# A change to a kernel

A Trainium2 kernel in raw Bass. Each change is traced through the code before it is run; then its result is given, and at the end why.

## The inputs

From the reference program:

~~~python
kernel_name = 'mk_gnn_resnorm_d4_gnn_r8_95ef42'
~~~

The reference program's inputs, by name, type and shape:

~~~text
x: float32 [12500, 128]
src: int32 [200000]
dst: int32 [200000]
edge_weight: float32 [200000]
L1_gnn_W_conv: float32 [128, 128]
L1_gnn_b_conv: float32 [128]
L1_gnn_gate_W: float32 [128, 64]
L1_gnn_gate_b: float32 [64]
L1_gnn_W1: float32 [64, 128, 256]
L1_gnn_b1: float32 [64, 256]
L1_gnn_W2: float32 [64, 256, 128]
L1_gnn_b2: float32 [64, 128]
L1_gnn_bn_gamma: float32 [128]
L1_gnn_bn_beta: float32 [128]
L3_gnn_W1: float32 [128, 128]
L3_gnn_b1: float32 [128]
L3_gnn_W2: float32 [128, 128]
L3_gnn_b2: float32 [128]
L3_gnn_Wres: float32 [128, 128]
L3_gnn_bres: float32 [128]
~~~

## The kernel

This version passes the check below. Parts that the changes do not touch are left out, as marked.

~~~python
from contextlib import ExitStack
import concourse.bass as bass
from concourse import mybir
N, D, E = 12500, 128, 200000
P = 128
NT = -(-N // P)
NPAD = NT * P
TB = 7
NB = NT // TB
BW = TB * P
LASTN = N - (NB - 1) * BW
KC = 4
GE = KC * P
NG = -(-E // GE)
# ... lines 15 to 21 left out
WIN = P
ACCW = NPAD + WIN
# ... lines 24 to 32 stand in the diff
assert NB * TB == NT and TURNS * SLOTS + 1 == NG and EREST % 64 == 0
def program(nc, x, src, dst, edge_weight, W_conv, b_conv, gate_W, gate_b, W1e, b1e, W2e, b2e,
            bn_gamma, bn_beta, W1, b1, W2, b2, Wres, bres, out):
    f32, bf16, i32, u32 = mybir.dt.float32, mybir.dt.bfloat16, mybir.dt.int32, mybir.dt.uint32
    ALU, ACT, AX = mybir.AluOpType, mybir.ActivationFunctionType, mybir.AxisListType
    ds = bass.ds
    ctx = ExitStack()
    with ctx:
        def sb(name, shape, dt=f32):
            return ctx.enter_context(nc.sbuf_tensor(name, shape, dt))
        def sem(name):
            return ctx.enter_context(nc.semaphore(name))
# ... lines 45 to 52 stand in the diff
        shared = sb("shared", [P, ACCW])
        work = sb("work", [P, 6272])
        src_t = sb("src_t", [P, NCOL], i32)
        rel_t = sb("rel_t", [P, NCOL])
        w_t = sb("w_t", [P, NCOL])
        base_row = sb("base_row", [1, NG], i32)
        extra_row = sb("extra_row", [1, NG], i32)
        any_extra = sb("any_extra", [1, 1], i32)
        idx = sb("idx", [P, SLOTS, KC], i32)
        ident = sb("ident", [P, P])
        iota = sb("iota", [P, P])
        iota_b = sb("iota_b", [P, P], bf16)
        before = sb("before", [P, P])
        ones = sb("ones", [P, P])
        zeros = sb("zeros", [P, T0W])
        small = sb("small", [P, 18, NT])
        w_gcn = sb("w_gcn", [P, D + NE])
        col = sb("col", [P, 8])
        bconv_bc = sb("bconv_bc", [P, D])
        gateb_bc = sb("gateb_bc", [P, NE])
        b1_t = sb("b1_t", [P, 2, NE])
        bn_mv = sb("bn_mv", [P, 4])
        bn_wide = sb("bn_wide", [P, 2, P])
        run = sb("run", [P, 2, NE])
        mv = sb("mv", [P, 2, TB, 2])
        sd = sb("sd", [P, 2, TB])
        def part(t, at, shape, dt=None):
            n = 1
            for m in shape:
                n *= m
            v = t[:, at:at + (n // 2 if dt is bf16 else n)]
            if dt is not None:
                v = v.bitcast(dt)
            names = "abcd"[:len(shape)]
            if len(shape) == 1:
                return v
            sizes = {c: m for c, m in zip(names[1:], shape[1:])}
            return v.rearrange(f"p ({' '.join(names)}) -> p {' '.join(names)}", **sizes)
# ... lines 91 to 97 left out
        send_row = part(w_t, 10 * NT + 2 * D + 12 * NB, (2, 2 * TB), i32)
# ... lines 99 to 118 left out
        cols = part(acc, at0 + P // 2, (2, 3, KC), bf16)
# ... lines 120 to 125 left out
        later = part(acc, at0, (2, KC))
        keep = part(acc, at0 + 2 * KC, (KC,))
# ... lines 128 to 141 stand in the diff
        rel_x = part(work, 6192, (KC,))
        idx_x = part(work, 6196, (KC,), i32)
        b1_rows = work[0:NE, 5376:5376 + DH]
        w_conv_t = part(work, 5376 + DH, (D,))
        gate_w = part(work, 5376 + DH + D, (NE,))
# ... lines 147 to 149 left out
        slot = part(work, 0, (7, TB, D))
# ... lines 151 to 164 left out
        pp = [ctx.enter_context(nc.psum_tensor(f"pp{n}", [P, 1024], f32)) for n in range(4)]
        win = [pp[0][:, 0:512], pp[0][:, 512:1024], pp[1][:, 0:512]]
# ... lines 167 to 182 left out
        prep = sem("prep")
        rel_ready, srcf_ready = sem("rel_ready"), sem("srcf_ready")
# ... lines 185 to 205 stand in the diff
        layer_done = sem("layer_done")
# ... lines 207 to 212 stand in the diff
        rstd_ready, stat_ready = sem("rstd_ready"), sem("stat_ready")
        tab_ready = sem("tab_ready")
# ... lines 215 to 218 left out
        buffers_zero = sem("buffers_zero")
        c_staged, c_up, c_new, c_kept = sem("c_staged"), sem("c_up"), sem("c_new"), sem("c_kept")
# ... lines 221 to 229 stand in the diff
        c_late = sem("c_late")
        n_prod, n_shift = sem("n_prod"), sem("n_shift")
# ... lines 232 to 235 left out
        e_bias_in = sem("e_bias_in")
        block = ctx.enter_context(nc.Block())
        def after(eng, s, n):
            if not isinstance(n, int) or n > 0:
                eng.wait_ge(s, n)
        def apart(eng, s, n):
            eng.wait_ge(s, n)
            eng.sem_inc(noted[eng.engine.name], 1)
# ... lines 244 to 260 left out
        def groups(eng, body, turns=TURNS, begin=None):
# ... lines 262 to 270 left out
        def rounds(eng, body, begin=None):
# ... lines 272 to 280 left out
        def extra_windows(eng, body, begin=None):
            for k in range(KC):
                eng.wait_ge(scattered[k], 16 * NG)
            flag = eng.value_load(any_extra[0:1, 0:1], min_val=0, max_val=NT)
            with eng.If(flag > 0):
                with eng.Fori(0, NG) as g:
                    n = eng.value_load(extra_row[0:1, ds(g, 1)], min_val=0, max_val=NT)
                    with eng.If(n > 0):
                        if begin:
# ... lines 290 to 301 stand in the diff
        STORES = NB // 2
        @block.sync
        def _(sp):
# ... lines 305 to 320 left out
            sp.dma_start(X[0:N - (NT - 1) * P, NT - 1, :], x[(NT - 1) * P:N, :]).then_inc(x_in, 16)
# ... lines 322 to 328 left out
            for n, g in enumerate((g_base, g_extra)):
                sp.dma_start(group_numbers[n, 0:(NQ - 1) * P].rearrange("(q p) -> p q", p=P),
                             g[:, 0:NQ - 1], allow_slow_non_contiguous=True).then_inc(numbers_out, 16)
                sp.dma_start(group_numbers[n, (NQ - 1) * P:NG].rearrange("(p a) -> p a", a=1),
                             g[0:GREST, NQ - 1:NQ], allow_slow_non_contiguous=True).then_inc(numbers_out, 16)
# ... lines 334 to 340 stand in the diff
                             tab0[:, s, :, :]).then_inc(table_stored0[s], 16)
            sp.wait_ge(pool_const, 1)
            sp.dma_start(table0[NPAD:NPAD + WIN, :], zeros[:, :]).then_inc(pad_zero, 16)
            batches(sp, store0)
            bases = {}
            def load_bases(turn):
                for s in range(SLOTS if not isinstance(turn, int) or turn < TURNS else 1):
                    bases[s] = sp.value_load(base_row[0:1, ds(turn * SLOTS + s, 1)], min_val=0, max_val=N - 1)
            def load_window(g, s, turn):
                after(sp, taken, g - 2)
                sp.dma_start(window0[:, s % 3, :], table0[ds(bases[s], WIN), :]).then_inc(window_in[s % 3], 16)
            def load_extra(g, j):
                first = sp.value_load(base_row[0:1, ds(g, 1)], min_val=0, max_val=N - 1)
                take(sp, z_go)
# ... lines 355 to 361 stand in the diff
            rounds(sp, load_window, load_bases)
# ... lines 363 to 370 left out
            def store_table(layer):
                view = tables[layer].rearrange("(t p) d -> p t d", p=P)
                def body(b, s, turn):
                    sp.wait_ge(tab_ready, (layer - 1) * NB + b + 1)
                    sp.dma_start(view[:, tiles(b), :], slot[:, 2 + s, :, :]).then_inc(tab_stored[s], 16)
                batches(sp, body)
            store_table(1)
# ... lines 378 to 409 stand in the diff
                sp.dma_start(tables[3].rearrange("(t p) d -> p t d", p=P)[:, tiles(b), :],
                             X[:, tiles(b), :]).then_inc(tab_stored[s], 16)
            batches(sp, store3)
            def load_rows(b, s):
                after(sp, r_up, b - 1)
                sp.dma_start(slot[:, s, :, :],
                             tables[3].rearrange("(t p) d -> p t d", p=P)[:, tiles(b), :]).then_inc(r_in[s], 16)
            def store_out(b, s):
                sp.wait_ge(x_ready, 3 * NB + b + 1)
                sp.dma_start(out[ds(b * BW, BW), :].rearrange("(t p) d -> p t d", p=P),
                             X[:, tiles(b), :]).then_inc(out_stored, 16)
# ... lines 421 to 433 left out
            sp.dma_start(out[b * BW:b * BW + (TB - 1) * P, :].rearrange("(t p) d -> p t d", p=P),
                         X[:, b * TB:NT - 1, :]).then_inc(out_stored, 16)
            sp.dma_start(out[(NT - 1) * P:N, :], X[0:N - (NT - 1) * P, NT - 1, :]).then_inc(out_stored, 16)
            sp.wait_ge(out_stored, 16 * (NB + 1))
        @block.gpsimd
        def _(pool):
            pool.memset(X[:, NT - 1, :], 0.0).then_inc(x_pad, 1)
# ... lines 441 to 465 left out
            def gather(layer):
# ... lines 467 to 470 left out
                def rows(s, chunks):
# ... lines 472 to 476 left out
                def body(g, s, turn):
                    apart(pool, idx_ready, (layer - 1) * NG + g + 1)
                    rows(s, KC)
# ... lines 480 to 498 left out
            def clear_sums(layer):
                def body(b, s, turn):
                    pool.wait_ge(y_ready, layer * NB + b + 1)
                    pool.tensor_copy(acc[:, ds(b * BW, BW)].rearrange("p (t d) -> p t d", d=D), blank).then_inc(cleared, 1)
                batches(pool, body)
            def add_rows(rows, picked, k, done):
                pool.indirect_dma_start(
                    out=sums0[k], out_offset=bass.IndirectOffsetOnAxis(ap=picked, axis=0), in_=rows, in_offset=None,
                    bounds_check=NPAD + P - 1, oob_is_err=True, compute_op=ALU.add).then_inc(done, 16)
# ... lines 508 to 520 left out
            def scatter_extra(g, j):
# ... lines 522 to 525 left out
                pool.sem_inc(z_done, 1)
            pool.wait_ge(sums_zero, 16 * KC)
# ... lines 528 to 532 left out
            def send(b, s, turn):
                apart(pool, c_route, b + 1)
                for j in range(TB):
                    for k in range(2):
                        pool.indirect_dma_start(
                            out=expert_in, out_offset=bass.IndirectOffsetOnAxis(ap=send_row[:, s, 2 * j + k:2 * j + k + 1], axis=0),
                            in_=slot[:, 2 + s, j, :], in_offset=None,
                            bounds_check=NE * CROWS - 1, oob_is_err=False).then_inc(sent[s], 16)
            batches(pool, send)
            def fetch(b, s, turn):
                apart(pool, k_idx, b + 1)
                for j in range(TB):
                    for k in range(2):
                        pool.indirect_dma_start(
# ... lines 547 to 554 stand in the diff
                pool.wait_ge(y_ready, NB + b - 1)
                pool.tensor_tensor(slot[:, 4 + s, :, :], X[:, tiles(b), :],
                                   bn_bc[:, 1, :].unsqueeze(1).to_broadcast([P, TB, D]), ALU.add).then_inc(n_shift, 1)
# ... lines 558 to 566 left out
            def residual(b, s, turn):
                pool.wait_ge(y_ready, 3 * NB + b - 1)
                pool.tensor_tensor(slot[:, 5 + s, :, :], X[:, tiles(b), :],
                                   bias_bc[:, :].unsqueeze(1).to_broadcast([P, TB, D]), ALU.add).then_inc(r_xb, 1)
            batches(pool, residual)
        @block.scalar
        def _(act):
            act.wait_ge(pool_const, 1)
            for k in range(KC):
                act.dma_start(sums0[k].rearrange("(t p) d -> p t d", p=P),
                              zeros[:, :].unsqueeze(1).to_broadcast([P, NT + 1, T0W])).then_inc(sums_zero, 16)
# ... lines 578 to 580 left out
            for q in range(NQ):
                m = P if q < NQ - 1 else GREST
                cols = slice(q * GE, q * GE + KC * m)
                act.wait_ge(src_up, q + 1)
                act.activation(src_t[:, cols].rearrange("p (g k) -> p k g", k=KC),
                               pp[3][:, 0:512].rearrange("p (k g) -> p k g", k=KC)[:, :, 0:m], ACT.Copy).then_inc(src_down, 1)
                act.wait_ge(w_up, q + 1)
                act.activation(w_t[:, cols].rearrange("p (g k) -> p k g", k=KC),
                               pp[3][:, 512:1024].rearrange("p (k g) -> p k g", k=KC)[:, :, 0:m], ACT.Copy).then_inc(w_down, 1)
            act.wait_ge(w_pe, 1)
            act.activation(w_conv_t[:, :], pp[1][:, 512:640], ACT.Copy).then_inc(w_act, 1)
            act.activation(b1_t[:, :, :], pp[1][:, 640:768].rearrange("p (h e) -> p h e", h=2), ACT.Copy).then_inc(w_act, 1)
            act.wait_ge(x_in, 16 * (NB + 1))
            act.wait_ge(x_pad, 1)
            def squares(b, s, turn):
                after(act, sq_summed, b - 1)
                act.activation(slot[:, 4 + s, :, :], X[:, tiles(b), :], ACT.Square).then_inc(sq_made, 1)
            batches(act, squares)
            act.wait_ge(sq_summed, NB)
            act.activation(small[:, 1, :], small[:, 0, :], ACT.Sqrt).then_inc(a_act, 1)
            act.wait_ge(a_dve, 1)
# ... lines 602 to 608 stand in the diff
            def weigh_rows(g, ws):
                act.copy(wrow[:, ws, :, T0W - 1].rearrange("p (a k) -> p a k", a=2), by_bank(picked_ps)[:, :, :, T0W - 1])
                for k in range(KC):
                    i = act.activation(wrow[:, ws, k, 0:T0W - 1], chunk_at(picked_ps, k)[:, 0:T0W - 1], ACT.Copy,
# ... lines 613 to 616 left out
            def weigh(g, s):
                act.wait_ge(taken, g + 1)
                after(act, combined, g - 1)
                weigh_rows(g, s % 2).then_inc(weighted, 1)
            def rows_by_source(g, s, turn):
# ... lines 622 to 625 left out
                act.wait_ge(combined, g + 1)
                keep_rows(s % 3).then_inc(rows_ready, 1)
            def rows_extra(g, j):
                take(act, z_taken)
                weigh_rows(g, 0).then_inc(z_weighted, 1)
                take(act, z_combined)
                keep_rows(0).then_inc(z_rows, 1)
# ... lines 633 to 637 left out
            def gather(layer):
# ... lines 639 to 641 left out
                def body(g, s, turn):
                    act.wait_ge(summed, (layer - 1) * NG + g + 1)
                    source_rows(g + SLOTS, s)
# ... lines 645 to 647 left out
            def deviation(layer):
                def body(b, s, turn):
                    act.wait_ge(mv_ready, layer * NB + b + 1)
                    act.activation(sd[:, s, :], mv[:, s, :, 1], ACT.Sqrt, bias=col[:, 4:5]).then_inc(sd_ready, 1)
# ... lines 652 to 662 left out
            def down(b, s, turn):
# ... lines 664 to 666 left out
                act.activation(slot[:, 4 + s, :, :], parts0[:, s, 0, :, 0:D], ACT.Square).then_inc(evacuated, 1)
# ... lines 668 to 679 left out
            def keep_new(b, s, turn):
                act.wait_ge(c_new, b + 1)
                act.activation(acc[:, ds(b * BW, BW)], slot_w[:, 2 + s, :], ACT.Copy).then_inc(c_kept, 1)
# ... lines 683 to 704 stand in the diff
            batches(act, keep_sum)
            act.wait_ge(bn_step, 1)
            act.activation(bn_mv[:, 2:3], bn_mv[:, 1:2], ACT.Sqrt, bias=col[:, 4:5]).then_inc(bn_sd, 1)
# ... lines 708 to 719 left out
            def hidden3(b, s, turn):
                act.wait_ge(r_up, b + 1)
                after(act, r_y, b - 1)
                act.activation(r_xt_sb[:, s, :], pp[0][:, 0:BW], ACT.Copy).then_inc(r_xt, 1)
                act.wait_ge(r_z, b + 1)
                act.activation(r_z_sb[:, s, :].rearrange("p (a n) -> p a n", a=2),
                               pp[1][:, :].rearrange("p (a n) -> p a n", a=2)[:, :, 0:BW // 2], ACT.Relu,
                               bias=col[:, 3:4]).then_inc(r_zt, 1)
            batches(act, hidden3, deviation(3))
        @block.tensor
        def _(pe):
# ... lines 731 to 812 left out
            def sums(layer):
# ... lines 814 to 818 left out
                def body(g, s, turn, chunks=KC):
                    pe.wait_ge(msg_in[s], msg_at(layer, s, turn) if chunks == KC else layer * USES[s])
                    after(pe, added, (layer - 1) * NG + g - 2)
                    pe.wait_ge(hot_ready, (layer - 1) * NG + g + 1)
                    window(s % 3, s, s % 3, chunks).then_inc(summed, 1)
# ... lines 824 to 827 left out
                with pe.If(flag > 0):
                    with pe.Fori(0, NG) as g:
                        n = pe.value_load(extra_row[0:1, ds(g, 1)], min_val=0, max_val=NT)
                        with pe.If(n > 0):
                            with pe.Fori(0, n):
                                pe.wait_ge(x_hot, 1)
                                pe.sem_clear(x_hot)
                                window(0, 0, 0, KC).then_inc(x_sum, 1)
# ... lines 836 to 845 left out
            def counts(b, s, turn):
                pe.wait_ge(c_hot, b + 1)
                after(pe, c_route, b - 1)
                for j in range(TB):
                    to = pp[1][:, s * 512 + j * NE:s * 512 + (j + 1) * NE]
                    pe.matmul(to, before[:, :], c_pick[:, s, j, :], start=True, stop=False)
                    for i in range(j):
                        pe.matmul(to, ones[:, :], c_pick[:, s, i, :], start=False, stop=False)
# ... lines 854 to 895 stand in the diff
                for j in range(TB):
                    i = pe.transpose(node_ps[s][:, j * P:(j + 1) * P], slot[:, 4 + s, j, :], ident[:, :])
# ... lines 898 to 900 left out
            for n in range(2):
                i = pe.matmul(pp[0][:, n * P:(n + 1) * P], bn_wide[:, n, :], ident[:, :], start=True, stop=True)
# ... lines 903 to 937 left out
        def _(dve):
# ... lines 939 to 973 left out
            def square_sums(b, s, turn):
                dve.wait_ge(sq_made, b + 1)
                dve.tensor_reduce(small[:, 0, tiles(b)], slot[:, 4 + s, :, :], AX.X, ALU.add).then_inc(sq_summed, 1)
# ... lines 977 to 983 left out
            dve.tensor_tensor(small[:, 4, :], small[:, 2, :], small[:, 3, :], ALU.mult).then_inc(a_dve, 1)
            dve.wait_ge(a_dve, 3)
            dve.tensor_tensor(small[:, 5, :], small[:, 4, :], small[:, 4, :], ALU.mult).then_inc(a_dve, 1)
            dve.wait_ge(a_dve, 4)
            dve.tensor_tensor(small[:, 5, :], small[:, 5, :], small[:, 0, :], ALU.mult).then_inc(a_dve, 1)
            dve.wait_ge(a_dve, 5)
            dve.tensor_scalar(small[:, 5, :], small[:, 5, :], -1.0, 1.0, ALU.mult, ALU.add).then_inc(a_dve, 1)
# ... lines 991 to 996 left out
            dve.tensor_scalar(small[:, 8, :], small[:, 6, :], 2.0, -1.0, ALU.mult, ALU.add).then_inc(a_dve, 1)
            dve.wait_ge(a_dve, 9)
            def table0_rows(b, s, turn):
                after(dve, table_stored0[s], 16 * turn)
                for j in range(TB):
                    dve.tensor_scalar(tab0[:, s, j, 0:D], X[:, b * TB + j, :], small[:, 7, ds(b * TB + j, 1)], None, ALU.mult)
# ... lines 1003 to 1006 left out
            dve.tensor_copy(bn_wide[:, 0, :], col[:, 0:1].to_broadcast([P, P])).then_inc(w_dve, 1)
# ... lines 1008 to 1021 stand in the diff
            dve.wait_ge(src_down, NQ)
            dve.wait_ge(rel_down, NQ + 1)
            dve.tensor_tensor(dst_n.rearrange("p (g k) -> p g k", k=KC), rel_t[:, :].rearrange("p (g k) -> p g k", k=KC),
                              base_bc.unsqueeze(2).to_broadcast([P, NG, KC]), ALU.add).then_inc(bits_ready, 1)
            dve.wait_ge(bits_ready, 1)
            shift = P.bit_length() - 1
# ... lines 1028 to 1041 left out
            dve.tensor_scalar(less_dump, src_t[:, :], col[:, 6:7], None, ALU.subtract).then_inc(bits_ready, 1)
# ... lines 1043 to 1077 left out
            def step(i):
# ... lines 1079 to 1097 left out
            def sums(layer):
# ... lines 1099 to 1109 left out
                def body(g, s, turn):
                    make_hot(g + 1, (s + 1) % SLOTS)
                    dve.wait_ge(summed, (layer - 1) * NG + g + 1)
                    after(dve, added, (layer - 1) * NG + g)
                    add_window(s % 3, bases[s]).then_inc(added, 1)
# ... lines 1115 to 1126 left out
                with dve.If(flag > 0):
                    with dve.Fori(0, NG) as g:
                        n = dve.value_load(extra_row[0:1, ds(g, 1)], min_val=0, max_val=NT)
                        with dve.If(n > 0):
# ... lines 1131 to 1137 left out
                            with dve.Fori(0, n) as j:
# ... lines 1139 to 1146 left out
                                at = nc.s_assert_within(first + WIN * (j + 1), WIN, N - 1,
# ... lines 1148 to 1152 left out
            def moments(layer, y):
                def body(b, s, turn):
                    dve.wait_ge(y_ready, layer * NB + b + 1)
                    for j in range(TB):
                        i = dve.bn_stats(stat[:, s, j, :], slot[:, y + s, j, :])
                    i.then_inc(stat_ready, 1)
                    apart(dve, stat_ready, layer * NB + b + 1)
                    for j in range(TB):
                        i = dve.bn_aggr(mv[:, s, j, :], stat[:, s, j, :])
                    i.then_inc(mv_ready, 1)
                return body
            def normal(layer, y):
                def body(b, s, turn):
                    dve.wait_ge(sd_ready, layer * NB + b + 1)
                    dve.reciprocal(sd[:, s, :], sd[:, s, :]).then_inc(rstd_ready, 1)
                    dve.wait_ge(rstd_ready, layer * NB + b + 1)
                    for j in range(TB):
                        i = dve.tensor_scalar(X[:, b * TB + j, :], slot[:, y + s, j, :], mv[:, s, j, 0:1], sd[:, s, j:j + 1],
                                              ALU.subtract, ALU.mult)
                    i.then_inc(x_ready, 1)
# ... lines 1173 to 1269 left out
            def place(b, s, turn):
                own = lambda n: dve.wait_ge(c_late, C_LATE * b + n)
                top, pos, valid, kept, row, prob = (c_small[:, s, n, :] for n in (2, 3, 4, 5, 6, 7))
# ... lines 1273 to 1288 left out
                dve.scalar_tensor_tensor(row, top, float(CROWS), pos, ALU.mult, ALU.add).then_inc(c_late, 1)
# ... lines 1290 to 1292 left out
                dve.tensor_tensor(kept, pos, valid, ALU.mult).then_inc(c_late, 1)
# ... lines 1294 to 1297 left out
                dve.tensor_tensor(by_node(send_row[:, s, :].rearrange("p (j k) -> p j k", k=2)), two(row),
# ... lines 1299 to 1302 left out
            dve.wait_ge(degree, 2)
# ... lines 1304 to 1332 stand in the diff
                dve.tensor_copy(fetch_row[:, s, :].rearrange("p (j k) -> p j k", k=2), pair_row[:, tiles(b), :]).then_inc(k_idx, 1)
# ... lines 1334 to 1358 left out
            dve.tensor_tensor(bn_mv[:, 3:4], bn_mv[:, 2:3], col[:, 1:2], ALU.mult).then_inc(bn_step, 1)
            dve.wait_ge(bn_step, 3)
            dve.tensor_tensor(bn_mv[:, 2:3], bn_mv[:, 0:1], bn_mv[:, 3:4], ALU.mult).then_inc(bn_step, 1)
            dve.wait_ge(bn_step, 4)
            dve.tensor_tensor(bn_mv[:, 2:3], col[:, 2:3], bn_mv[:, 2:3], ALU.subtract).then_inc(bn_step, 1)
# ... lines 1364 to 1426 left out
~~~

## The check

Each version is built for the chip and then run in the instruction-level simulator with its race detector on. The run must end, and the outputs must be finite and agree with the reference within bounds. A version can fail by a data race, a semaphore race, a deadlock, NaN or inf, wrong values, a read of memory that it has not written, or a refusal by the build. The simulator fills memory that was never written with NaN and refuses most reads of bytes that still belong to an earlier tile.

## Change 1, to the kernel above

~~~diff
--- before.py
+++ after.py
@@ -24,9 +24,14 @@
 T0W = D + 2
 NE, DH = 64, 256
 CAP = 2 * (-(-2 * N // NE))
-ET = 7
+ET = 8
 EP = -(-CAP // ET)
 CROWS = ET * EP
+UT = 4
+UROWS = UT * EP
+UPE = ET // UT
+QUAD = 4
+EROWS = NE * CROWS + QUAD * UROWS
 FAR = 1 << 20
 EPS_NORM, EPS_DEN, CLIP = 1e-15, 1e-10, 1.0 - 1e-07
 LN_EPS = BN_EPS = 1e-05
@@ -45,8 +50,8 @@
         table0 = nc.dram_tensor("table0", [NPAD + WIN, T0W], f32).ap()
         tables = [table0] + [nc.dram_tensor(f"table{n}", [NPAD, D], f32).ap() for n in (1, 2, 3)]
         sums0 = [nc.dram_tensor(f"sums0_{k}", [NPAD + P, T0W], f32).ap() for k in range(KC)]
-        expert_in = nc.dram_tensor("expert_in", [NE * CROWS, D], f32).ap()
-        expert_out = nc.dram_tensor("expert_out", [NE * CROWS, D], f32).ap()
+        expert_in = nc.dram_tensor("expert_in", [EROWS, D], f32).ap()
+        expert_out = nc.dram_tensor("expert_out", [EROWS, D], f32).ap()
         group_numbers = nc.dram_tensor("group_numbers", [2, NQ * P], i32).ap()
         X = sb("X", [P, NT, D])
         acc = sb("acc", [P, ACCW])
@@ -128,14 +133,26 @@
         unread = part(acc, at0 + 3 * KC, (KC, P))
         base_bc = part(acc, at0 + 3 * KC + GE, (NG,), i32)
         assert at0 + 3 * KC + GE + NG <= NPAD
-        e_rows = part(shared, 0, (2, ET, D))
-        e_rows_t = part(shared, 1792, (2, CROWS))
-        e_hid = part(shared, 3360, (2, 2, CROWS))
-        e_y = part(shared, 6496, (2, ET, D))
-        e_w1 = part(shared, 8288, (2, DH))
-        e_w2 = part(shared, 8800, (2, 2, D))
-        e_b2 = part(shared, 9312, (2, D))
-        e_bias = part(shared, 9568, (2, 2))
+        e_at = 0
+        def e_part(shape):
+            nonlocal e_at
+            n = 1
+            for m in shape:
+                n *= m
+            e_at += n
+            return part(shared, e_at - n, shape)
+        e_rows, e_y = e_part((QUAD, UT, D)), e_part((QUAD, UT, D))
+        e_w1, e_w2 = e_part((QUAD, DH)), e_part((QUAD, 2, D))
+        e_b2, e_bias = e_part((QUAD, D)), e_part((2, 2))
+        e_rows_t, e_hid = e_part((2, UROWS)), e_part((2, 2, UROWS))
+        assert e_at <= 10752
+        flat = lambda a, n: small[:, a:a + n, :].rearrange("p a t -> p (a t)")
+        u_one, u_n, u_incl, u_past, u_prod = (small[:, n, 0:NE] for n in (4, 5, 8, 9, 13))
+        u_nt = flat(6, 2)[0:NE, 0:P]
+        u_col = small[:, 14, 0:8]
+        u_quads = small[:, 15, 0:1].bitcast(i32)
+        unit_row = flat(10, 3)[0:1, 0:2 * P].bitcast(i32)
+        quads = small[0:1, 16, 0:1].bitcast(i32)
         msg = part(work, 0, (SLOTS, KC, D))
         rows0 = part(work, 0, (3, KC, T0W))
         hot = part(work, 4656, (3, KC, WIN))
@@ -185,21 +202,19 @@
         rel_up, src_up, w_up = sem("rel_up"), sem("src_up"), sem("w_up")
         rel_down, src_down, w_down = sem("rel_down"), sem("src_down"), sem("w_down")
         numbers_out, numbers_in = sem("numbers_out"), sem("numbers_in")
-        edges_ready = sem("edges_ready")
         sq_made, sq_summed = sem("sq_made"), sem("sq_summed")
         a_dve, a_act = sem("a_dve"), sem("a_act")
         row_made, table_stored0 = sem("row_made"), [sem("table_stored0_0"), sem("table_stored0_1")]
         idx_ready = sem("idx_ready")
         msg_in = [sem(f"msg_in{s}") for s in range(SLOTS)]
-        sums_zero, pad_zero, bases_in = sem("sums_zero"), sem("pad_zero"), sem("bases_in")
+        sums_zero, pad_zero = sem("sums_zero"), sem("pad_zero")
         cols_ready, spread, hot0_ready, route0 = sem("cols_ready"), sem("spread"), sem("hot0_ready"), sem("route0")
         window_in = [sem(f"window_in{s}") for s in range(3)]
         taken, weighted, combined, rows_ready = sem("taken"), sem("weighted"), sem("combined"), sem("rows_ready")
         scattered = [sem(f"scattered{k}") for k in range(KC)]
         sum_in = [sem("sum_in0"), sem("sum_in1")]
-        z_go, z_cols, z_spread, z_win, z_hot, z_taken, z_weighted, z_combined, z_rows, z_sent, z_done, z_step = (
-            sem(f"extra0_{n}") for n in ("go", "cols", "spread", "win", "hot", "taken", "weighted", "combined", "rows",
-                                         "sent", "done", "step"))
+        z_go, z_cols, z_win, z_taken, z_weighted, z_combined, z_rows = (
+            sem(f"extra0_{n}") for n in ("go", "cols", "win", "taken", "weighted", "combined", "rows"))
         hot_ready, hist_ready, route_step = sem("hot_ready"), sem("hist_ready"), sem("route_step")
         summed, hist_summed = sem("summed"), sem("hist_summed")
         added = sem("added")
@@ -207,6 +222,7 @@
         bits_ready = sem("bits_ready")
         degree, degree_sqrt = sem("degree"), sem("degree_sqrt")
         x_idx, x_msg, x_got, x_hot, x_sum, x_step = (sem(f"extra_{n}") for n in ("idx", "msg", "got", "hot", "sum", "step"))
+        z_sent, z_done, z_hot, z_spread, z_step = x_msg, x_got, x_hot, x_sum, x_step
         half_staged, staged, evacuated, reduced = sem("half_staged"), sem("staged"), sem("evacuated"), sem("reduced")
         b_dve, b_act = sem("b_dve"), sem("b_act")
         y_ready, mv_ready, sd_ready, x_ready = sem("y_ready"), sem("mv_ready"), sem("sd_ready"), sem("x_ready")
@@ -221,9 +237,10 @@
         c_scores, c_step, c_exp = sem("c_scores"), sem("c_step"), sem("c_exp")
         c_hot, c_cum, c_route = sem("c_hot"), sem("c_cum"), sem("c_route")
         sent = [sem("sent0"), sem("sent1")]
-        e_in = [sem("e_in0"), sem("e_in1")]
+        e_in = [sem(f"e_in{s}") for s in range(QUAD)]
         e_up, e_down, e_mm1, e_act, e_mm2, e_yup = (sem(f"e_{n}") for n in ("up", "down", "mm1", "act", "mm2", "yup"))
-        e_out = [sem("e_out0"), sem("e_out1")]
+        e_out = [sem(f"e_out{s}") for s in range(QUAD)]
+        u_pe, u_dve, units_ready = sem("u_pe"), sem("u_dve"), sem("units_ready")
         k_idx, k_half, k_sum, k_kept, k_up, k_stat = (sem(f"k_{n}") for n in ("idx", "half", "sum", "kept", "up", "stat"))
         k_in = [sem("k_in0"), sem("k_in1")]
         bn_step, bn_sd, bn_up, bn_done = sem("bn_step"), sem("bn_sd"), sem("bn_up"), sem("bn_done")
@@ -290,12 +307,24 @@
                             begin(g)
                         with eng.Fori(0, n) as j:
                             body(g, j)
+        def quads_of(eng, body, last=None):
+            eng.wait_ge(units_ready, 1)
+            further = eng.value_load(quads, min_val=0, max_val=NE * UPE // QUAD - 2)
+            for s in range(QUAD):
+                body(s, s, 0)
+            with eng.Fori(1, further + (1 if last else 2)) as q:
+                for s in range(QUAD):
+                    body(QUAD * q + s, s, q)
+            if last:
+                for s in range(QUAD):
+                    last(QUAD * further + QUAD + s, s, further + 1)
         def take(eng, s):
             eng.wait_ge(s, 16 if s is z_win else 1)
             eng.sem_clear(s)
         LAST = NG - 1
         PREP_STEPS = 5
         B_STEPS = (7, 11)
+        U_STEPS = 10
         BN_STEPS = 6
         USES = [TURNS * KC * 16 + (KLAST * 16 if s == 0 else 0) for s in range(SLOTS)]
         msg_at = lambda layer, s, turn: (layer - 1) * USES[s] + (turn + 1) * (KC * 16)
@@ -334,7 +363,7 @@
             sp.wait_ge(numbers_out, 64)
             sp.dma_start(base_row[:, :], group_numbers[0:1, 0:NG]).then_inc(numbers_in, 16)
             sp.dma_start(extra_row[:, :], group_numbers[1:2, 0:NG]).then_inc(numbers_in, 16)
-            sp.dma_start(base_bc, group_numbers[0:1, 0:NG].rearrange("a g -> (a g)").partition_broadcast(P)).then_inc(bases_in, 16)
+            sp.dma_start(base_bc, group_numbers[0:1, 0:NG].rearrange("a g -> (a g)").partition_broadcast(P)).then_inc(numbers_in, 16)
             def store0(b, s, turn):
                 sp.wait_ge(row_made, b + 1)
                 sp.dma_start(table0.rearrange("(t p) d -> p t d", p=P)[:, tiles(b), :],
@@ -355,7 +384,7 @@
                 at = nc.s_assert_within(first + WIN * (j + 1), WIN, N - 1,
                                         skip_runtime_bounds_check_because="no window begins beyond the group's last node")
                 sp.dma_start(window0[:, 0, :], table0[ds(at, WIN), :]).then_inc(z_win, 16)
-            sp.wait_ge(numbers_in, 32)
+            sp.wait_ge(numbers_in, 48)
             sp.wait_ge(pad_zero, 16)
             for n in range(2):
                 sp.wait_ge(table_stored0[n], 16 * (NB // 2))
@@ -378,32 +407,36 @@
             for to, of in ((w1_sb, W1), (w2_sb, W2), (wres_sb, Wres), (bias_bc, b2.partition_broadcast(P)),
                            (bres_bc, bres.partition_broadcast(P))):
                 sp.dma_start(to, of).then_inc(weights3_in, 16)
-            def expert_load(e, s):
-                after(sp, e_mm2, e - 1)
-                after(sp, e_yup, e - 1)
+            first_row = {}
+            def unit_load(u, s, q):
+                e = sp.value_load(unit_row[0:1, ds(u, 1)], min_val=0, max_val=NE - 1)
+                first_row[s] = sp.value_load(unit_row[0:1, ds(u + P, 1)], min_val=0, max_val=EROWS - UROWS)
+                after(sp, e_mm2, u - (QUAD - 1))
+                after(sp, e_yup, u - (QUAD - 1))
                 sp.dma_start(e_rows[0:EP, s, :, :],
-                             expert_in[ds(e * CROWS, CROWS), :].rearrange("(t p) d -> p t d", p=EP)).then_inc(e_in[s], 16)
+                             expert_in[ds(first_row[s], UROWS), :].rearrange("(t p) d -> p t d", p=EP)).then_inc(e_in[s], 16)
                 sp.dma_start(e_w1[:, s, :], W1e.rearrange("e p h -> p e h")[:, ds(e, 1), :]
                              .rearrange("p e h -> p (e h)")).then_inc(e_in[s], 16)
                 sp.dma_start(e_w2[:, s, :, :], W2e.rearrange("e (h p) d -> p (e h) d", p=P)[:, ds(e * 2, 2), :])\
                     .then_inc(e_in[s], 16)
                 sp.dma_start(e_b2[0:EP, s, :], b2e[ds(e, 1), :].rearrange("e d -> (e d)").partition_broadcast(EP))\
                     .then_inc(e_in[s], 16)
-            def expert_store(e, s):
-                sp.wait_ge(e_yup, e + 1)
-                sp.dma_start(expert_out[ds(e * CROWS, CROWS), :].rearrange("(t p) d -> p t d", p=EP),
+            def unit_store(u, s):
+                row = sp.value_load(unit_row[0:1, ds(u + P, 1)], min_val=0, max_val=EROWS - UROWS)
+                sp.wait_ge(e_yup, u + 1)
+                sp.dma_start(expert_out[ds(row, UROWS), :].rearrange("(t p) d -> p t d", p=EP),
                              e_y[0:EP, s, :, :]).then_inc(e_out[s], 16)
+            def unit_moves(u, s, q):
+                unit_load(u, s, q)
+                if not isinstance(u, int) or u >= 2:
+                    unit_store(u - 2, (s + 2) % QUAD)
             for s in range(2):
                 sp.wait_ge(sent[s], 16 * 2 * TB * (NB // 2))
-            expert_load(0, 0)
-            expert_load(1, 1)
-            expert_store(0, 0)
-            with sp.Fori(1, NE // 2) as i:
-                expert_load(2 * i, 0)
-                expert_store(2 * i - 1, 1)
-                expert_load(2 * i + 1, 1)
-                expert_store(2 * i, 0)
-            expert_store(NE - 1, 1)
+            def last_moves(u, s, q):
+                unit_moves(u, s, q)
+                if s >= QUAD - 2:
+                    unit_store(u, s)
+            quads_of(sp, unit_moves, last_moves)
             store_table(2)
             def store3(b, s, turn):
                 sp.wait_ge(x_ready, 2 * NB + b + 1)
@@ -547,8 +580,10 @@
                             out=slot[:, 2 * s + k, j, :], out_offset=None, in_=expert_out,
                             in_offset=bass.IndirectOffsetOnAxis(ap=fetch_row[:, s, 2 * j + k:2 * j + k + 1], axis=0),
                             bounds_check=NE * CROWS - 1, oob_is_err=False).then_inc(k_in[s], 16)
-            for s in range(2):
-                pool.wait_ge(e_out[s], 16 * (NE // 2))
+            pool.wait_ge(units_ready, 1)
+            further = pool.value_load(quads, min_val=0, max_val=NE * UPE // QUAD - 2)
+            for s in range(QUAD):
+                apart(pool, e_out[s], 16 * further + 32)
             batches(pool, fetch)
             pool.wait_ge(bn_done, 1)
             def shift(b, s, turn):
@@ -602,7 +637,7 @@
             act.activation(small[:, 2, :], small[:, 1, :], ACT.Tanh).then_inc(a_act, 1)
             def source_rows(g, s):
                 act.copy(idx[:, s, :], src_t[:, ds(g * KC, KC)]).then_inc(idx_ready, 1)
-            quarter = NE * ET // 4
+            quarter = EROWS // EP // 4
             for n in range(4):
                 rows = expert_in[n * quarter * EP:(n + 1) * quarter * EP, :].rearrange("(t p) d -> p t d", p=EP)
                 act.dma_start(rows, zeros[0:EP, 0:D].unsqueeze(1).to_broadcast([EP, quarter, D])).then_inc(buffers_zero, 16)
@@ -683,22 +718,18 @@
                 act.wait_ge(c_scores, b + 1)
                 act.activation(c_small[:, s, 1, 0:TB], c_small[:, s, 0, 0:TB], ACT.Exp).then_inc(c_exp, 1)
             batches(act, keep_new)
-            def hidden(e, s):
-                act.copy(e_bias[:, s, :], b1_t[:, :, ds(e, 1)].rearrange("p h e -> p (h e)")).then_inc(e_bias_in, 1)
-                act.wait_ge(e_bias_in, e + 1)
+            def hidden(u, s, q):
+                e = act.value_load(unit_row[0:1, ds(u, 1)], min_val=0, max_val=NE - 1)
+                half = s % 2
+                after(act, e_act, 2 * (u - 1))
+                act.copy(e_bias[:, half, :], b1_t[:, :, ds(e, 1)].rearrange("p h e -> p (h e)")).then_inc(e_bias_in, 1)
+                after(act, e_mm2, u - 1)
+                act.wait_ge(e_bias_in, u + 1)
                 for h in range(2):
-                    for n in range(2):
-                        act.wait_ge(e_mm1, 4 * e + 2 * h + n + 1)
-                        if h == n == 0:
-                            after(act, e_mm2, e - 1)
-                        half = slice(n * CROWS // 2, (n + 1) * CROWS // 2)
-                        act.activation(e_hid[:, s, h, half], pp[1 + h][:, n * 512:n * 512 + CROWS // 2], ACT.Gelu,
-                                       bias=e_bias[:, s, h:h + 1]).then_inc(e_act, 1)
-            hidden(0, 0)
-            hidden(1, 1)
-            with act.Fori(1, NE // 2) as i:
-                hidden(2 * i, 0)
-                hidden(2 * i + 1, 1)
+                    act.wait_ge(e_mm1, 2 * u + h + 1)
+                    act.activation(e_hid[:, half, h, :], pp[1 + half][:, h * 512:h * 512 + UROWS], ACT.Gelu,
+                                   bias=e_bias[:, half, h:h + 1]).then_inc(e_act, 1)
+            quads_of(act, hidden)
             def keep_sum(b, s, turn):
                 act.wait_ge(k_sum, b + 1)
                 act.activation(acc[:, ds(b * BW, BW)], slot_w[:, 4 + s, :], ACT.Copy).then_inc(k_kept, 1)
@@ -854,42 +885,47 @@
                     i = pe.matmul(to, ones[:, :], run[:, s, :], start=False, stop=True)
                 i.then_inc(c_cum, 1)
             batches(pe, product1, counts)
-            def turn_rows(e, s):
-                pe.wait_ge(e_in[s], 64 * (e // 2 + 1) if isinstance(e, int) else 32 * (e - s) + 64)
-                after(pe, e_down, e)
-                for j in range(ET):
-                    at = j // 4 * 512 + j % 4 * EP
-                    i = pe.transpose(pp[0][:, at:at + EP], e_rows[0:EP, s, j, :], ident[0:EP, 0:EP])
+            pe.wait_ge(c_step, 7 * NB)
+            pe.wait_ge(c_new, NB)
+            pe.matmul(pp[2][:, 0:NE], ones[:, :], run[:, NB % 2, :], start=True, stop=True).then_inc(u_pe, 1)
+            pe.wait_ge(u_dve, 2)
+            pe.transpose(pp[2][0:NE, NE:NE + P], u_n, ident[:, :]).then_inc(u_pe, 1)
+            pe.wait_ge(u_dve, 3)
+            pe.matmul(pp[2][:, NE + P:2 * NE + P], u_nt, before[0:NE, 0:NE], start=True, stop=True).then_inc(u_pe, 1)
+            pe.wait_ge(u_dve, U_STEPS)
+            for n in range(2):
+                i = pe.matmul(pp[2][0:1, (2 + n) * P:(3 + n) * P], u_col[:, 4 + n:5 + n], ident[:, :], start=True, stop=True)
+            i.then_inc(u_pe, 1)
+            def turn_rows(u, s, q):
+                pe.wait_ge(e_in[s], 64 * (q + 1))
+                after(pe, e_down, u - 1)
+                for j in range(UT):
+                    i = pe.transpose(pp[0][:, s % 2 * 512 + j * EP:s % 2 * 512 + (j + 1) * EP], e_rows[0:EP, s, j, :], ident[0:EP, 0:EP])
                 i.then_inc(e_up, 1)
-            def first_product(e, s):
-                pe.wait_ge(e_down, e + 1)
+            def first_product(u, s):
+                pe.wait_ge(e_down, u + 1)
+                after(pe, e_act, 2 * (u - 1))
                 for h in range(2):
-                    for n in range(2):
-                        after(pe, e_act, 4 * (e - 1) + 2 * h + n + 1)
-                        pe.matmul(pp[1 + h][:, n * 512:n * 512 + CROWS // 2], e_w1[:, s, h * P:(h + 1) * P],
-                                  e_rows_t[:, s, n * CROWS // 2:(n + 1) * CROWS // 2], start=True, stop=True)\
-                            .then_inc(e_mm1, 1)
-            def second_product(e, s):
-                pe.wait_ge(e_act, 4 * e + 4)
-                after(pe, e_yup, e)
-                for j in range(ET):
+                    pe.matmul(pp[1 + s % 2][:, h * 512:h * 512 + UROWS], e_w1[:, s, h * P:(h + 1) * P], e_rows_t[:, s % 2, :],
+                              start=True, stop=True).then_inc(e_mm1, 1)
+            def second_product(u, s):
+                pe.wait_ge(e_act, 2 * u + 2)
+                after(pe, e_yup, u - 1)
+                for j in range(UT):
                     for h in range(2):
-                        i = pe.matmul(pp[3][0:EP, j * D:(j + 1) * D], e_hid[:, s, h, j * EP:(j + 1) * EP],
-                                      e_w2[:, s, h, :], start=(h == 0), stop=(h == 1))
+                        i = pe.matmul(pp[3][0:EP, s % 2 * 512 + j * D:s % 2 * 512 + (j + 1) * D],
+                                      e_hid[:, s % 2, h, j * EP:(j + 1) * EP], e_w2[:, s, h, :], start=(h == 0), stop=(h == 1))
                 i.then_inc(e_mm2, 1)
-            turn_rows(0, 0)
+            def unit_products(u, s, q, ahead=True):
+                if ahead or s + 2 < QUAD:
+                    turn_rows(u + 2, (s + 2) % QUAD, q + (s + 2) // QUAD)
+                if ahead or s + 1 < QUAD:
+                    first_product(u + 1, (s + 1) % QUAD)
+                second_product(u, s)
+            turn_rows(0, 0, 0)
+            turn_rows(1, 1, 0)
             first_product(0, 0)
-            turn_rows(1, 1)
-            second_product(0, 0)
-            with pe.Fori(1, NE // 2) as i:
-                first_product(2 * i - 1, 1)
-                turn_rows(2 * i, 0)
-                second_product(2 * i - 1, 1)
-                first_product(2 * i, 0)
-                turn_rows(2 * i + 1, 1)
-                second_product(2 * i, 0)
-            first_product(NE - 1, 1)
-            second_product(NE - 1, 1)
+            quads_of(pe, unit_products, lambda u, s, q: unit_products(u, s, q, False))
             def turn1(b, s, turn):
                 pe.wait_ge(k_sum, b + 1)
                 after(pe, k_stat, b - 1)
@@ -1008,14 +1044,13 @@
             dve.wait_ge(w_pe, 2)
             dve.tensor_copy(w_gcn[:, D:D + NE], pp[1][:, 512:512 + NE])
             dve.tensor_tensor(gateb_bc[:, :], gateb_bc[:, :], pp[1][:, 512 + NE:512 + 2 * NE], ALU.add).then_inc(w_dve, 1)
-            dve.wait_ge(numbers_in, 32)
+            dve.wait_ge(numbers_in, 48)
             dve.tensor_copy(extra_f[:, :], extra_row[:, :]).then_inc(prep, 1)
             dve.wait_ge(prep, PREP_STEPS + 1)
             dve.tensor_reduce(extra_f[:, 0:1], extra_f[:, :], AX.X, ALU.max).then_inc(prep, 1)
             dve.wait_ge(prep, PREP_STEPS + 2)
             dve.tensor_copy(any_extra[:, :], extra_f[:, 0:1]).then_inc(prep, 1)
             dve.wait_ge(consts_made, 10)
-            dve.wait_ge(bases_in, 16)
             dve.wait_ge(numbers_out, 64)
             dve.wait_ge(src_up, NQ)
             dve.wait_ge(w_up, NQ)
@@ -1304,29 +1339,57 @@
             dve.tensor_tensor(self_scale[:, :], in_scale[:, 1, :], in_scale[:, 2, :], ALU.mult).then_inc(degree, 1)
             dve.wait_ge(degree, 3)
             dve.tensor_scalar(self_scale[:, :], self_scale[:, :], 1.0, None, ALU.add).then_inc(degree, 1)
-            def expert_rows(e, s):
-                dve.wait_ge(e_up, e + 1)
-                after(dve, e_mm1, 4 * (e - 1))
-                dve.tensor_copy(e_rows_t[:, s, 0:4 * EP], pp[0][:, 0:4 * EP])
-                dve.tensor_copy(e_rows_t[:, s, 4 * EP:CROWS], pp[0][:, 512:512 + (ET - 4) * EP]).then_inc(e_down, 1)
-            def expert_answer(e, s):
-                dve.wait_ge(e_mm2, e + 1)
-                after(dve, e_out[s], 16 * (e // 2) if isinstance(e, int) else 8 * (e - s))
-                dve.tensor_tensor(e_y[0:EP, s, :, :], pp[3][0:EP, 0:ET * D].rearrange("p (t d) -> p t d", d=D),
-                                  e_b2[0:EP, s, :].unsqueeze(1).to_broadcast([EP, ET, D]), ALU.add).then_inc(e_yup, 1)
-            expert_rows(0, 0)
-            expert_rows(1, 1)
-            expert_answer(0, 0)
-            expert_rows(2, 0)
-            expert_answer(1, 1)
-            with dve.Fori(1, NE // 2 - 1) as i:
-                expert_rows(2 * i + 1, 1)
-                expert_answer(2 * i, 0)
-                expert_rows(2 * i + 2, 0)
-                expert_answer(2 * i + 1, 1)
-            expert_rows(NE - 1, 1)
-            expert_answer(NE - 2, 0)
-            expert_answer(NE - 1, 1)
+            by_unit = lambda n: dve.wait_ge(u_dve, n)
+            total, past_at = pp[2][:, 0:NE], pp[2][:, NE + P:2 * NE + P]
+            dve.wait_ge(u_pe, 1)
+            dve.tensor_scalar(u_one, total, 0.0, None, ALU.is_gt).then_inc(u_dve, 1)
+            by_unit(1)
+            dve.scalar_tensor_tensor(u_n, total, float(UROWS), u_one, ALU.is_gt, ALU.add).then_inc(u_dve, 1)
+            dve.wait_ge(u_pe, 2)
+            dve.tensor_copy(u_nt, pp[2][0:NE, NE:NE + P]).then_inc(u_dve, 1)
+            dve.wait_ge(u_pe, 3)
+            by_unit(2)
+            dve.tensor_tensor(u_incl, past_at, u_n, ALU.add).then_inc(u_dve, 1)
+            by_unit(4)
+            dve.tensor_scalar(u_past, u_incl, col[:, 5:6], None, ALU.is_le).then_inc(u_dve, 1)
+            by_unit(5)
+            dve.tensor_tensor(u_prod, u_past, u_n, ALU.mult).then_inc(u_dve, 1)
+            by_unit(6)
+            expert, before_it, units, nth = (u_col[:, n:n + 1] for n in range(4))
+            dve.tensor_reduce(expert, u_past, AX.X, ALU.add)
+            dve.tensor_reduce(before_it, u_prod, AX.X, ALU.add)
+            dve.tensor_reduce(units, u_n, AX.X, ALU.add).then_inc(u_dve, 1)
+            by_unit(7)
+            dve.tensor_scalar(u_col[:, 4:5], expert, float(NE - 1), None, ALU.min)
+            dve.tensor_scalar(u_quads, units, float(QUAD - 1), None, ALU.add)
+            dve.tensor_tensor(nth, col[:, 5:6], before_it, ALU.subtract).then_inc(u_dve, 1)
+            by_unit(8)
+            dve.tensor_scalar(u_quads, u_quads, QUAD.bit_length() - 1, None, ALU.arith_shift_right)
+            dve.tensor_scalar(nth, nth, float(UROWS), None, ALU.mult).then_inc(u_dve, 1)
+            by_unit(9)
+            dve.tensor_scalar(u_quads, u_quads, -2.0, 0.0, ALU.add, ALU.max)
+            dve.scalar_tensor_tensor(u_col[:, 5:6], expert, float(CROWS), nth, ALU.mult, ALU.add).then_inc(u_dve, 1)
+            dve.wait_ge(u_pe, 4)
+            by_unit(U_STEPS)
+            dve.tensor_copy(unit_row, pp[2][0:1, 2 * P:4 * P])
+            dve.tensor_copy(quads, u_quads[0:1, :]).then_inc(units_ready, 1)
+            def unit_rows(u, s):
+                dve.wait_ge(e_up, u + 1)
+                after(dve, e_mm1, 2 * (u - 1))
+                dve.tensor_copy(e_rows_t[:, s % 2, :], pp[0][:, s % 2 * 512:s % 2 * 512 + UROWS]).then_inc(e_down, 1)
+            def unit_answer(u, s, q):
+                dve.wait_ge(e_mm2, u + 1)
+                after(dve, e_out[s], 16 * q)
+                dve.tensor_tensor(e_y[0:EP, s, :, :], pp[3][0:EP, s % 2 * 512:s % 2 * 512 + UT * D].rearrange("p (t d) -> p t d", d=D),
+                                  e_b2[0:EP, s, :].unsqueeze(1).to_broadcast([EP, UT, D]), ALU.add).then_inc(e_yup, 1)
+            def unit_steps(u, s, q, ahead=True):
+                if ahead or s + 2 < QUAD:
+                    unit_rows(u + 2, (s + 2) % QUAD)
+                unit_answer(u, s, q)
+            dve.wait_ge(units_ready, 1)
+            unit_rows(0, 0)
+            unit_rows(1, 1)
+            quads_of(dve, unit_steps, lambda u, s, q: unit_steps(u, s, q, False))
             def rows_of(b, s, turn):
                 after(dve, k_in[s], 16 * 2 * TB * turn)
                 dve.wait_ge(c_late, C_LATE * NB)
~~~

### Trace

1. Hunks in order.
 - Constants: ET=8, EP, UT, UROWS, UPE, QUAD, EROWS.
 - DRAM: `expert_in` and `expert_out` grow to EROWS rows.
 - `shared`: expert buffers repacked with 4 load slots and 2 hidden slots. `small`: slots 4-16 get `u_*`, `unit_row`, `quads`.
 - Semaphores: `edges_ready`, `bases_in` and five `z_*` go (the five become aliases of `x_*`). `e_in` and `e_out` widen to four, and `u_pe`, `u_dve`, `units_ready` are added.
 - `quads_of`: a runtime loop over quads of units.
 - SP: `base_bc` counts on `numbers_in`; unit loads and stores.
 - Pool: waits on four `e_out`.
 - ACT: `quarter`, `hidden`.
 - PE: unit table products in pp[2]; `turn_rows` in pp[0], `first_product` in pp[1]/pp[2], `second_product` in pp[3].
 - DVE: unit table arithmetic, `unit_rows`, `unit_answer`.

2. Sizes. CAP = 2*391 = 782, EP = 98, CROWS = 784, UROWS = 392. EROWS = 50176 + 1568 = 51744. `quarter` = 528/4 = 132 and 4*132*98 = 51744, so every row is zeroed. The packed columns are 2048+2048+1024+1024+512+4+784+1568 = 9012, under the asserted 10752 and under ACCW = 12672. PSUM runs of 392 and 4*128 = 512 fp32 each stay inside one bank.

3. Semaphores: seven removed (`edges_ready`, `bases_in`, five z names), seven added (2+2+3). The total is unchanged. `numbers_in` now ends at 48, and both printed waiters ask for 48, the full total, so each DMA has landed. The aliased `z_*` users are mostly in lines left out; whether each pairs its clear there cannot be read.

4. Unit table. `total` is ones times `run[:, 0, :]`, a column sum on every partition. `u_n` = (total > 392) + (total > 0), at most 2. The transpose gives n_e on partition e; the product with `before[0:NE, 0:NE]` gives the exclusive prefix, given the strict order its use in `counts` implies. For unit p, `expert` counts inclusive prefixes ≤ p, and the row is expert*784 + nth*392. Padding units have expert 64 and nth 0..3, so the last row is 50176+1176 = 51352 = EROWS-UROWS, inside the bound. Who writes `col[:, 5:6]` and the last `run`, and who else holds those `small` slots, is left out.

5. Handshake of the table. DVE increments are: u_one 1, u_n 2, u_nt 3, u_incl 4, u_past 5, u_prod 6, reduces 7, then 8, 9, 10 = U_STEPS. PE waits 2 before the transpose, 3 before the prefix product and 10 before the last two. Each pp[2] read is therefore finished before PE writes that bank again, which respects the Trainium skill's PSUM rule that engines be kept apart by bank. The first loop write to pp[2] is `first_product(1, 1)`, inside `quads_of`, after `units_ready`. No collision here.

6. Loop bounds. `further` = max(ceil(units/4)-2, 0), at most 30, matching max_val. ACT runs q = 0, then 1..further+1. With `last` and `further` ≥ 1, q = 0, then 1..further, then further+1. For those values both give further+2 quads.

7. Slot reuse. `unit_load(u)` waits `e_mm2` and `e_yup` ≥ u-3, so unit u-4 has been multiplied and answered. For u=4 that is 1. Each load adds 64 to `e_in[s]`, and `turn_rows` asks 64*(q+1): 64 at q=0, 128 at q=1. `unit_answer` waits `e_out[s]` ≥ 16*q, covering earlier stores of that slot. Consistent.

8. First quad by hand. SP: load 0, load 1, load 2, store 0 (waits `e_yup` ≥ 1), load 3, store 1. PE: turn 0, turn 1, first 0, then turn 2, first 1, second 0. Second 0 needs loads 0..2, all issued before store 0. Then turn 3, first 2, second 1 need load 3, issued before store 1. This moves.

9. Middle quad, q=1: load 4 waits `e_yup` ≥ 1, then store 2 waits `e_yup` ≥ 3. Second 2 follows turn 4, whose load precedes store 2. The invariant is that the store of unit v may be waited on only after load v+2 is issued, since PE runs turn v+2 before second v. It holds throughout `unit_moves`.

10. Last quad, base B = 4*(further+1). Does the tail keep that invariant? SP runs `last_moves`:
 - s=0: load B, store B-2.
 - s=1: load B+1, store B-1.
 - s=2: load B+2, store B, then by `if s >= QUAD - 2` also `unit_store(u, s)`, the store of B+2.
 - s=3: load B+3, store B+1, store B+3.
 So store B+2 is placed before load B+3.

11. What store B+2 waits for: `sp.wait_ge(e_yup, u + 1)`, i.e. B+3. That needs `unit_answer(B+2)`, which needs `e_mm2` ≥ B+3, from `second_product(B+2)`. PE in the last quad: at s=1, `if ahead or s + 2 < QUAD` is false for ahead=False and s=1 (3 < 4)? Corrected: 1+2 = 3 is less than 4, so it is true and `turn_rows(B+3, 3, q)` is issued. Its line is `pe.wait_ge(e_in[s], 64 * (q + 1))` on `e_in[3]`.

12. `e_in[3]` receives 64 per quad, only from `unit_load` with s=3. Before load B+3 it stands at 64*q, one load short. PE stops at turn B+3 before `second_product(B+1)`, so `e_mm2` stays at B+1 and `e_yup` at most B+1. SP, whose waits block its stream, holds at B+3 and never reaches load B+3. DVE stands in `unit_rows(B+3)` on `e_up`. The circle is SP → DVE → PE → SP, and no other engine adds to either semaphore.

13. Does the data avoid it? With `further` ≥ 1 the same tail runs: SP waits `e_yup` ≥ B+3 while PE waits `e_in[3]` ≥ 64*(q+1) and it holds 64*q. Every such value gives the same circle.

14. Remaining places. Pool waits `e_out[s]` ≥ 16*further+32, the right total for further+2 stores, but the last ones never come. ACT copies `e_bias` after `e_act` of unit u-2 and writes `e_hid` after `e_mm2` of u-2; both are ordered. Dropped pairs fetch by lines partly left out, reached only after the hang.

15. Weighing: the table, bounds and slot guards hold on the printed lines. The tail on SP waits for the answer of the last quad's third unit before loading its fourth, which PE needs first. This is certain on every schedule. Unseen uses of `small` or of the aliased semaphores are only possible faults. The forecast is a run that stops in the last quad of the expert loop.

Verdict before the run: it deadlocks (chance of passing: 3 in 100).

### Result

The version deadlocked.

~~~text
DeadlockException: Deadlock detected!
simulate(): machine quiescent with 6 timeline(s) still parked — deadlock:
  Core 0: SP waits for DVE, DVE waits for PE, PE waits for SP.
  The program has branches, so an instruction said to be still to come may never run.
  Core 0: SP is stuck at I-14148 (FusedRegOps, just before kernel.py:427): e_yup (Sem218) is 85 and must be >= 87. DVE I-11135 (TensorTensor, kernel.py:1383) would add 1, but comes 3 instructions after I-14611, where DVE is stuck; 2 more instructions would add to it.
  Core 0: DVE is stuck at I-14611 (FusedRegOps, just before kernel.py:1379): e_up (Sem213) is 87 and must be >= 88. PE I-7181 (Matmult, kernel.py:903) would add 1, but comes 4 instructions after I-7177, where PE is stuck.
  Core 0: PE is stuck at I-7177 (EventSemaphore, just before kernel.py:903): e_in3 (Sem212) is 1344 and must be >= 1408. SP I-1415 (DMACopy, kernel.py:416) would add 16, but comes 12 instructions after I-14148, where SP is stuck; 3 more instructions would add to it.
  Core 0: PL is stuck at I-2616 (EventSemaphore, just after kernel.py:584): e_out1 (Sem220) is 336 and must be >= 352. SP I-1449 (DMACopy, kernel.py:427) would add 16, but comes 24 instructions after I-14148, where SP is stuck.
  Core 0: ACT is stuck at I-4716 (Activation, kernel.py:730): e_mm1 (Sem215) is 172 and must be >= 173. PE I-7188 (Matmult, kernel.py:909) would add 1, but comes 7 instructions after I-7177, where PE is stuck; 3 more instructions would add to it.
~~~

## Trying a fix

Steps 10 to 12 found it. With B = 84, SP wants `e_yup` (Sem218) at 87 for the store of unit 86, while PE wants `e_in3` at 1408 and finds 1344. The repair must place that store after load 87, inside `last_moves`.

~~~diff
--- before.py
+++ after.py
@@ -435,5 +435,6 @@
             def last_moves(u, s, q):
                 unit_moves(u, s, q)
-                if s >= QUAD - 2:
+                if s == QUAD - 1:
+                    unit_store(u - 1, s - 1)
                     unit_store(u, s)
             quads_of(sp, unit_moves, last_moves)
~~~

The tail on SP becomes load B+3, store B+1, store B+2, store B+3, so PE gets its last load before SP waits on B+2. Each slot is still stored once per quad, so Pool's totals of 16 * further + 32 stay right. The stores use the same row lookup as before. The remaining risk is a fault after the expert loop that the deadlock hid, such as a race or wrong values in the fetch; the printed lines show none. Chance of passing: 90 in 100.

The patched version passed the check.

The pass confirms that moving the store of B+2 behind load B+3 cures the deadlock, and that no fault hidden behind it fails the check; the patched version was not run on a chip. It adds no order beyond the need: the tail's stores now follow unit order, and every load and store of the change remains. The patch gives up no part of the change, and the printed tails on PE and DVE need no mending.

## Why change 1 failed

Each instruction stream stops at its wait, so an increment that ends the wait must neither stand behind it nor depend on anything behind it. Here the answer of unit B+2 depended on load B+3, which stood behind SP's wait; this comes from the code and the message. Before the change, `expert_store(NE - 1, 1)` stood after every load, and each earlier store after the next expert's load. A chip would hang too (not run): the Trainium skill's page "Debugging Trainium Hangs" names an unsatisfiable set of semaphore waits as a cause.

The trace in hindsight. The forecast was right, and by the true cause. Steps 9 to 12 decide the case and hold: step 9 gives the order that the stores have to keep, step 10 finds the place that breaks it, and steps 11 and 12 close the circle. Step 14's remark that the last stores never come is too wide: SP issues slot 0's last store, of unit B, before its stuck wait, and Pool passes `e_out0`. It holds for slots 1 to 3, and Pool stops at `e_out1`, as the message shows.

Steps 3 and 4 left open the aliased semaphores and other holders of the `small` slots, which rest on left-out lines. The patched version ran to its end and passed with both as the change left them, so neither brought a fault that the check finds.

To carry over. When a software-pipelined loop gets a separate last trip, write out each engine's order for that trip and check that no step waits for a result whose producer, directly or through other engines, first needs a load or any other step that comes later in the same instruction stream.
